# A change to a kernel

A Trainium2 kernel in Tile. Each change is traced through the code before it is run; then its result is given, and at the end why.

## The inputs

From the reference program:

~~~python
kernel_name = 'mk_gnn_resnorm_d1_gnn_r8_d3ed68'
~~~

The reference program's inputs, by name, type and shape:

~~~text
x: float32 [12500, 256]
src: int32 [212500]
dst: int32 [212500]
L0_gnn_W_gc: float32 [256, 256]
L0_gnn_b_gc: float32 [256]
L0_gnn_W_res: float32 [256, 256]
L0_gnn_b_res: float32 [256]
L0_gnn_Wg: float32 [256, 64]
L0_gnn_bg: float32 [64]
L0_gnn_w1: float32 [64, 256, 512]
L0_gnn_b1: float32 [64, 512]
L0_gnn_w2: float32 [64, 512, 256]
L0_gnn_b2: float32 [64, 256]
L0_gnn_gamma: float32 [256]
L0_gnn_beta: float32 [256]
~~~

## The kernel

This version passes the check below. Parts that the changes do not touch are left out, as marked.

~~~python
import heapq
from contextlib import ExitStack
import concourse.bass as bass
import concourse.tile as tile
from concourse import mybir
from concourse._compat import with_exitstack
F32 = mybir.dt.float32
F16 = mybir.dt.float16
BF16 = mybir.dt.bfloat16
I32 = mybir.dt.int32
U32 = mybir.dt.uint32
AF = mybir.ActivationFunctionType
ALU = mybir.AluOpType
AX = mybir.AxisListType
PSUM = bass.MemoryType.PSUM
DRAM = bass.MemoryType.DRAM
P = 128
N = 12500
D = 256
H = 512
E = 64
CAP = 1024
EPS = 1e-5
M = 212500
# ... lines 25 to 27 left out
EP = 125
EC = M // EP
# ... lines 30 to 34 left out
SW = 78
SEG = -(-EC // SW)
RK = 8
GR = 12
HG = 34
HC = HG * GR
HE = HC * P
L = 1624
NL = -(-(M - HE) // L)
UG = HG + NL
MC = UG * GR
SKIP = L - GR * P
BITS = SKIP.bit_length()
LAST = M - HE - (NL - 1) * L
assert LAST <= GR * P
ROWS = MC - (GR - -(-LAST // P))
PA = 40
# ... lines 52 to 59 stand in the diff
ET = 56
NOWHERE = 2 * NP
# ... lines 62 to 79 stand in the diff
ZR = NP - NA
TOKENS_A = [
    27, 26, 25, 24, 23, 22, 21, 20, 19, 19, 18, 18, 18, 18, 18, 18, 17, 17, 17, 16, 16, 16, 16,
    15, 15, 14, 14, 13, 13, 13, 13, 13, 12, 12, 12, 12, 12, 12, 12, 11, 11, 11, 11, 10, 10, 10,
# ... lines 84 to 93 left out
assert MOST_A <= 4 * P
WIDE = 3
RPE = CAP // P
NSLOT = E * RPE
# ... lines 98 to 104 left out
DL = D + E
# ... lines 106 to 134 left out
):
    nc = tc.nc
    V, S, T, GP = nc.vector, nc.scalar, nc.tensor, nc.gpsimd
    DVE, SP = mybir.EngineType.DVE, mybir.EngineType.SP
# ... lines 139 to 141 left out
    dram = ctx.enter_context(tc.tile_pool(name="dram", bufs=1, space=DRAM))
    const = ctx.enter_context(tc.tile_pool(name="const", bufs=1))
    h_d = dram.tile([N, D], F32, name="h_d")
# ... lines 145 to 165 left out
    tables = route.tile([P, 2, 2, NSLOT], I32)
    snd = route.tile([P, NSLOT], BF16)
    total_a = route.tile([P, E], F32)
    slot_a = route.tile([P, NSLOT], I32)
    pos_a = route.tile([P, 2, TA], I32)
# ... lines 171 to 173 left out
    exp_a = route.tile([1, 2, E], I32)
# ... lines 175 to 181 left out
    acc2 = acc.rearrange("p (h n) -> p h n", h=2)
    xs = acc.rearrange("p (t d) -> p t d", d=D)
    edge_stack = ctx.enter_context(ExitStack())
    edge = edge_stack.enter_context(tc.tile_pool(name="edge", bufs=1))
    wcat = edge.tile([P, 4, DL], F32)
    bias = edge.tile([P, DL], F32)
# ... lines 188 to 196 stand in the diff
    bad_n = edge.tile([1, 1], I32)
    def by_group(v):
        return v.rearrange("p (g r) -> p g r", r=GR)
    def hot(o, v2, n, g, lane_b):
        p = v2.shape[0]
        V.tensor_tensor(
# ... lines 203 to 205 left out
            .to_broadcast([p, g, n // 2, 2]),
            v2[:, :, None, :].to_broadcast([p, g, n // 2, 2]),
            op=ALU.is_equal,
        )
    def rsqrt(pool, o, d, tag=""):
        shape = [d.shape[0], d.shape[1]]
        r = pool.tile(shape, F32, name="rsq_r" + tag)
        S.activation(r, d, AF.Sqrt)
# ... lines 214 to 228 left out
    ps2 = sums.enter_context(tc.tile_pool(name="s_ps2", bufs=2, space=PSUM))
    ps1 = sums.enter_context(tc.tile_pool(name="s_ps1", bufs=1, space=PSUM))
    inner = sums.enter_context(ExitStack())
    one = inner.enter_context(tc.tile_pool(name="s_one", bufs=1))
    hp = inner.enter_context(tc.tile_pool(name="s_hot", bufs=5))
# ... lines 234 to 236 left out
    p_banks = [ps1.tile([P, 4 * P], F32, name=f"p{i}") for i in range(2)]
    yp_a = ps1.tile([P, 2, D], F32, name="yp_a")
    hp_a = banks[1]
    RR, RINGS, OR = 4, 5, 4
    ring_all = one.tile([P, RINGS * RR * D1], F32, name="ring")
    ring = [
# ... lines 243 to 246 left out
    line = line_stack.enter_context(tc.tile_pool(name="line", bufs=1))
    HALF = (L + 2) // 2
    raw = line.tile([P, 2 * L + 2 * HALF], F32, name="lines")
    l_src = flat[:NL, :L]
    l_dst = raw[:NL, :L].bitcast(I32)
    l_buf = raw[:NL, L : 2 * L]
# ... lines 253 to 262 left out
    def scrap_of(n):
        nonlocal scrap_at
        v = src_col[:, scrap_at : scrap_at + n]
        scrap_at += n
        assert scrap_at <= MC
        return v
    def scrap_f(n):
        nonlocal scrap_r_at
        v = rel[:, scrap_r_at : scrap_r_at + n]
        scrap_r_at += n
        assert scrap_r_at <= MC
        return v
    dst_t = raw[:EP, :EC].bitcast(I32)
    dst_pc = dst.rearrange("(p c) -> p c", c=EC)
    nc.sync.dma_start(dst_t[:112], dst_pc[:112])
    S.dma_start(dst_t[112:], dst_pc[112:])
# ... lines 279 to 281 left out
    )
    blocks = [(a, min(P, HC - a)) for a in range(0, HC, P)]
    for k, e in enumerate((src, dst)):
        for i, (a, n) in enumerate(blocks):
# ... lines 286 to 304 stand in the diff
        allow_small_or_imprecise_dtypes=True,
    )
    diff = const.tile([P, P], I32)
    GP.iota(diff, pattern=[[1, P]], base=0, channel_multiplier=-1)
    place = const.tile([P, SW], F32)
    GP.iota(
        place, pattern=[[1, SW]], base=1, channel_multiplier=0,
        allow_small_or_imprecise_dtypes=True,
    )
    part_i = const.tile([P, 1], I32)
    GP.iota(part_i, pattern=[[1, 1]], base=0, channel_multiplier=1)
    slots = const.tile([P, NSLOT], F16)
    GP.iota(
        slots, pattern=[[1, NSLOT]], base=0, channel_multiplier=0,
# ... lines 319 to 321 left out
    for b in sorted(set(TOKENS_A), reverse=True):
        n = TOKENS_A.count(b)
        GP.iota(
            from_a[:, a : a + n], pattern=[[b * TU, n]], base=sum(TOKENS_A[:a]) * TU,
            channel_multiplier=0, allow_small_or_imprecise_dtypes=True,
        )
        a += n
    for k, sizes in enumerate((TOKENS_A, TOKENS_B)):
# ... lines 330 to 337 stand in the diff
    V.tensor_copy(idents[:, P:], ident)
    ident_b = scrap_of(64).bitcast(BF16)
    V.tensor_scalar(ident_b, diff, 0.0, None, op0=ALU.is_equal)
    ones_f = const.tile([P, P], F32)
    V.memset(ones_f, 1.0)
    lane = const.tile([P, P], F32)
    V.tensor_copy(lane, lane_b)
    before = const.tile([P, P], BF16)
    V.tensor_scalar(before, diff, 0.0, None, op0=ALU.is_gt)
    below = const.tile([P, E], F32)
    V.tensor_scalar(below, diff[:, :E], 0.0, None, op0=ALU.is_lt)
# ... lines 349 to 353 left out
    V.tensor_scalar(inside, part, RAG - 0.5, None, op0=ALU.is_lt)
    back = const.tile([P, 1], F32)
    V.tensor_scalar_mul(back, part, -1.0)
    steps = const.tile([P, P], F32)
    V.tensor_scalar(steps, diff, 1.0, -0.5, op0=ALU.is_equal, op1=ALU.mult)
    V.scalar_tensor_tensor(steps, ident, 0.5, steps, op0=ALU.mult, op1=ALU.add)
    wrap = const.tile([P, P], F32)
# ... lines 361 to 371 stand in the diff
        nc.sync.dma_start(xs[:r, t0 : t0 + n], part_of(x, t0, n))
    first = [(0, 7), (ET - 7, 7)] + [(t, 7) for t in range(7, ET - 7, 7)]
    second = [(t, n) for t, n in GROUPS if t >= ET] + [(NT - 1, 1)]
    for t0, n in first:
# ... lines 376 to 378 left out
    S.activation(root_at, root_at, AF.Sqrt)
    full, last_n = HC // P, HC % P
    for k, to in enumerate((src_col, rel)):
        S.copy(f_cols[:, k, :full], g_cols[:, k, :full])
        S.copy(f_cols[:last_n, k, full], g_cols[:last_n, k, full])
# ... lines 384 to 390 stand in the diff
        channel_multiplier=0, allow_small_or_imprecise_dtypes=True,
    )
    place = place[:, :EC]
    lent_rows = [flat.bitcast(F32)[:, k * D : (k + 1) * D] for k in range(8)]
# ... lines 395 to 397 left out
    lent_rows += [bias[:, :D]]
    assert len(lent_rows) == EX and EX % RR == 0
    def place_of(c):
        if c < EA:
            return xs[:, ET + c], None
        turn_of = EX + RINGS * RR
        k = (c - EA) % turn_of if c < EA + turn_of + EX else c - EA - turn_of
        if k < EX:
            return lent_rows[k], None
        u, k = divmod(k - EX, RR)
        return ring[u % RINGS][:, k], u % RINGS
    def first_row(c):
        GP.indirect_dma_start(
            out=place_of(c)[0][:, :D],
# ... lines 412 to 428 left out
    key = raw[:EP, EC : 2 * EC]
    ends = raw[:EP, 2 * EC : 2 * EC + EC // 2].bitcast(BF16)
    by_seg = ends[:, : (SEG - 1) * SW].rearrange("p (s c) -> p s c", c=SW)
    V.memset(pos[:, :, RK:], 0)
    V.memset(bad, 0.0)
    V.scalar_tensor_tensor(key, dst_t, float(P), place, op0=ALU.mult, op1=ALU.add)
    V.tensor_tensor(ends[:, : EC - 1], dst_t[:, : EC - 1], dst_t[:, 1:], op=ALU.is_lt)
    V.memset(by_seg[:, :, SW - 1 :], 1.0)
    V.memset(ends[:, EC - 1 :], 1.0)
    V.tensor_tensor(key, key, ends, op=ALU.mult)
    for s in range(SEG):
        V.max(top8[:, s * RK : (s + 1) * RK], key[:, s * SW : min((s + 1) * SW, EC)])
# ... lines 441 to 445 left out
    of_lo = [
        raw[:, EC + i * 2 * P : EC + (i + 1) * 2 * P].bitcast(BF16) for i in range(OH)
    ]
    spread_p = [yp_a.rearrange("p a b -> p (a b)"), tab]
# ... lines 450 to 456 stand in the diff
            )
        S.activation(o, b, AF.Square, bias=back)
        S.activation(o, o, AF.Relu, bias=ones_f[:, 0:1], scale=-1.0)
# ... lines 460 to 464 left out
    V.tensor_scalar(
        some_i, top_i, 7, P - 1, op0=ALU.arith_shift_right, op1=ALU.bitwise_and
    )
    V.tensor_copy(lo2, some_i[:, :, None].to_broadcast([EP, NS, 2]))
    V.tensor_single_scalar(some_i, top_i, 14, op=ALU.arith_shift_right)
    V.tensor_copy(hi2, some_i[:, :, None].to_broadcast([EP, NS, 2]))
# ... lines 471 to 473 left out
    V.tensor_tensor(
        len2.rearrange("p (s k) b -> p s k b", k=RK),
        pos[:, :, :RK, None].to_broadcast([EP, SEG, RK, 2]),
        pos[:, :, 1:, None].to_broadcast([EP, SEG, RK, 2]),
        op=ALU.subtract,
# ... lines 479 to 481 left out
    for j in range(RK):
# ... lines 483 to 485 left out
        of_j = slice(j * SEG, (j + 1) * SEG)
        hot(o_hi, hi2[:, of_j], NT, SEG, lane_b)
        by_two = o_hi.rearrange("p k (a b) -> p k a b", b=2)
        V.tensor_tensor(
            by_two, by_two,
            len2[:, of_j, None, :].to_broadcast([EP, SEG, NT // 2, 2]), op=ALU.mult,
        )
        hot(o_lo, lo2[:, of_j], P, SEG, lane_b)
        for i in range(SEG):
            T.matmul(
# ... lines 496 to 518 stand in the diff
        S.activation(a, d, AF.Sqrt)
        V.reciprocal(a, a)
        V.tensor_mul(b, a, a)
# ... lines 522 to 531 left out
    fac = scrap_f(NE)
# ... lines 533 to 559 left out
    def check_order():
        junk = ends[:, : EC - 1]
# ... lines 562 to 565 left out
    def check_runs():
        runs = top8[:, :SEG]
# ... lines 568 to 574 left out
    def check_windows():
        junk = raw[:, 2 * EC + EC // 2 : 2 * EC + EC // 2 + HC]
        for k, (lim_of, op) in enumerate(((0.0, ALU.is_lt), (float(W), ALU.is_ge))):
# ... lines 578 to 616 left out
        for _ in range(2)
# ... lines 618 to 624 left out
    assert spot <= 4 * PW
    def weights_in():
        nc.sync.dma_start(wg_sb, wg.rearrange("(c p) o -> p c o", p=P))
        for k, (w, b) in enumerate(((w_gc, b_gc), (w_res, b_res))):
# ... lines 629 to 632 left out
        nc.sync.dma_start(b_bc[:, 0], b_gc[None, :].to_broadcast([P, D]))
        nc.sync.dma_start(b_bc[:, 1], b_res[None, :].to_broadcast([P, D]))
        nc.sync.dma_start(bg_bc, bg[None, :].to_broadcast([P, E]))
    def spans(a=0):
        return [(b, min(b + L // 4, L)) for b in range(a, L, L // 4)]
    l_w, l_b = l_src, l_buf.bitcast(I32)
    before_ = l_dst.bitcast(F32)
    fit_p = yp_a[:, 0, 0:1]
    def marking():
        ops = []
        def each(f, a=0):
            for s, e in spans(a):
# ... lines 645 to 651 stand in the diff
            V.memset(left[:, L:], 0.0)
        ops.append(first)
        ops.append(lambda: V.tensor_scalar(
            at_w, l_dst, n0_lane[:NL], 255.0, op0=ALU.subtract, op1=ALU.min
        ))
        each(lambda a, b: V.tensor_tensor(
            is_self[:, a:b], l_src[:, a:b], l_dst[:, a:b], op=ALU.is_equal
        ))
        each(lambda a, b: V.tensor_tensor(
            again[:, a:b], l_dst[:, a:b], l_dst[:, a - 1 : b - 1], op=ALU.is_equal
        ), 1)
        each(lambda a, b: V.tensor_tensor(
            again[:, a:b], is_self[:, a:b], again[:, a:b], op=ALU.mult
        ), 1)
        ops.append(lambda: V.scalar_tensor_tensor(
# ... lines 667 to 673 stand in the diff
            ))
        def fitting():
# ... lines 676 to 683 stand in the diff
            )
            V.tensor_scalar(fits[:, 0:1], fits[:, 1:2], -1.0, 1.0, op0=ALU.mult, op1=ALU.add)
            V.tensor_scalar_mul(fits[:, 1:2], fits[:, 1:2], -1.0)
        ops.append(fitting)
        ops.append(lambda: V.memset(is_self, 1.0))
        ops.append(lambda: V.tensor_tensor_scan(
            before_, is_self, left[:, :L], 0.0, op0=ALU.mult, op1=ALU.add
        ))
        ops.append(fit)
        each(lambda a, b: V.scalar_tensor_tensor(
            left[:, a:b], before_[:, a:b], SKIP + 0.5, left[:, a:b],
            op0=ALU.is_lt, op1=ALU.mult,
        ))
        each(lambda a, b: V.scalar_tensor_tensor(
            l_buf[:, a:b], left[:, a + 1 : b + 1], float(MARK), at_w[:, a:b],
            op0=ALU.mult, op1=ALU.add,
        ))
        each(lambda a, b: V.scalar_tensor_tensor(
            l_w[:, a:b], l_w[:, a:b], float(2 * MARK), l_buf[:, a:b],
# ... lines 703 to 714 left out
    def squeeze(bit, a, n, q):
        by = 1 << bit
        lo = max(a, by)
# ... lines 718 to 732 left out
    def lag_at(t):
        return min(LAG if t < CA else LAG_B, max(1, (ROWS - 10 - t) // 12))
    def at_row(c, f):
        heapq.heappush(todo, (c, len(given_at), f))
        given_at.append(c)
    def later(t, f, k=1):
        at_row(t + k * lag_at(t), f)
    queue = {"gp": [], "pp": []}
    def take(name, t, f):
        queue[name].append(f)
        if len(queue[name]) == 1:
            later(t, f)
    def give(name, t, k=0.5):
        queue[name].pop(0)
        if queue[name]:
            later(t, queue[name][0], k)
    def sync(i, on):
        tc.add_manual_dep(
            i.ins, on.ins.name,
            mybir.DependencyInfo(mybir.DependencyClass.Sync, mybir.DependencyReason.DATA),
# ... lines 753 to 758 stand in the diff
        next_turn(t)
    def next_turn(t):
        while to_turn and turning[0] < 2:
            turning[0] += 1
            to_turn.pop(0)(t)
    def free_turn(t):
        turning[0] -= 1
        next_turn(t)
    spare = flat.bitcast(F32)
    o_of, o_last, row_last = {}, {}, {}
    o_sum = edge.tile([P, 16], F32)
    p_of, s_of = {}, {}
    def one_hot(c):
        assert c < laid_to[0]
        u, j = divmod(c, OR)
        if j == 0:
# ... lines 775 to 791 stand in the diff
            i = GP.indirect_dma_start(
                out=h_row[:, :D],
                out_offset=None,
                in_=x if c < NE else h_d,
                in_offset=bass.IndirectOffsetOnAxis(ap=src_col[:, c : c + 1], axis=0),
# ... lines 797 to 836 stand in the diff
        s = s_of["s"][:, g % 2]
        p = p_of.pop(g)
        if g < HG:
            S.copy(s[:, :n], p[:, :n])
            later(t, lambda t: hold(t, lambda t: turn(g, s, t)))
            return
        S.copy(s[:, D:], p[:, D:])
        at_row(t + 1, lambda t: add_own(g, s, p, t))
    def add_own(g, s, p, t):
        V.scalar_tensor_tensor(
            s[:, :D], own_of.pop(g), s[:, D:], p[:, :D], op0=ALU.mult, op1=ALU.add
        )
        later(t, lambda t: hold(t, lambda t: turn(g, s, t)))
    def turn(g, s, t):
        q = ps2.tile([P, 4 * P], F32, name="q")
# ... lines 852 to 877 stand in the diff
            begin_nodes(t)
    def begin_nodes(t):
        ready = NT if added[0] == UG else first_node(added[0]) // P
# ... lines 881 to 904 left out
    made = set()
# ... lines 906 to 942 left out
    def nodes(t0, n, t):
# ... lines 944 to 951 left out
        def scale(t):
# ... lines 953 to 971 left out
        def begin(t):
# ... lines 973 to 1065 left out
        def ranks(t):
            for i in range(n):
# ... lines 1068 to 1071 left out
                junk = of("junk", [P, E])
# ... lines 1073 to 1109 left out
        def entries(i, k, t):
            at = two.tile([P, NSLOT], BF16, name="at", bufs=4)
# ... lines 1112 to 1114 left out
            lo = v["lo"][:r, i, k : k + 1]
# ... lines 1116 to 1134 left out
    at = 0
# ... lines 1136 to 1138 left out
        for _ in range(k):
# ... lines 1140 to 1176 left out
    def order_of(one, total, room, ord_p, exp, over, by_turns=False):
        junk, cnt, pos, perm = one([E, E]), one([E, 1]), one([E, 2]), one([E, E])
# ... lines 1179 to 1184 left out
        V.scalar_tensor_tensor(
            junk, total[:E], cnt, below[:E], op0=ALU.is_equal, op1=ALU.mult,
            accum_out=pos[:, 1:2],
# ... lines 1188 to 1194 left out
        first, to = ord_p[:, 0], [exp[:, k] for k in range(2)]
# ... lines 1196 to 1202 left out
        V.tensor_reduce(over, more, axis=AX.X, op=ALU.add)
        return junk, cnt, perm
    rank_b, to_b = (sorted_[:, k].bitcast(F32) for k in range(2))
    def pass_a(t):
        began_a[0] = True
        GP.iota(
            rank_b, pattern=[[0, E], [P, RPE]], base=0, channel_multiplier=1,
            allow_small_or_imprecise_dtypes=True,
        )
        GP.iota(
            to_b, pattern=[[CAP, E], [P, RPE]], base=2 * ZR, channel_multiplier=1,
# ... lines 1214 to 1226 left out
        junk, cnt, perm = order_of(
# ... lines 1228 to 1269 left out
        def columns(q):
            i, b, m = parts_a[q]
            if i % 4 == 0:
                _, regs["sp", i // 4] = nc.values_load_multi_w_load_instructions(
                    exp_a[0:1, 0, i : i + 4],
                    engines=[SP],
                    min_val=0,
                    max_val=E - 1,
                    skip_runtime_bounds_check_because="exp_a is an order of the experts",
# ... lines 1279 to 1345 left out
        def turn_rows(q, k0, t):
            z = ps2.tile([P, 4 * P], F32, name="q")
            by = z.rearrange("p (c n) -> p c n", c=2)
# ... lines 1349 to 1384 left out
        def hidden_a(q, j, t):
# ... lines 1386 to 1390 left out
            hp = hp_of[q, j] = hp_a[:, at : at + m]
# ... lines 1392 to 1409 left out
        def product_a(q, k, n, t):
# ... lines 1411 to 1419 left out
            ends = second_products(y, h1[:, :, k * P : k * P + n], w2, n)
# ... lines 1421 to 1477 left out
    scratch = tab[:NL].bitcast(I32)
    def squeezing():
        ops = []
        for i in range(BITS):
            for a in range(0, L, 7 * E):
                n = min(7 * E, L - a)
                ops += squeeze(i, a, n, scratch[:, :n])
        for a in range(0, GR * P, 4 * P):
            v = slice(a, a + 4 * P)
            for k, to in enumerate(l_out):
                q = (before_, l_buf)[k][:, v].bitcast(I32)
                ops += [
                    lambda v=v, q=q, k=k: V.tensor_scalar(
                        q, l_w[:, v], 9, (1 << 14) - 1,
                        op0=ALU.arith_shift_right, op1=ALU.bitwise_and,
# ... lines 1493 to 1495 left out
                    lambda v=v, q=q, to=to: S.copy(to[:, v], q),
                ]
        return ops
# ... lines 1499 to 1525 stand in the diff
        )
# ... lines 1527 to 1532 stand in the diff
    def digits(u):
        k0 = u * CK
        n = min(CK, KG - k0) * G
        s = src_t[:, k0 * G : k0 * G + n]
        dig = digs[u % 2][:, :n]
        V.tensor_single_scalar(dig, s, 7, op=ALU.arith_shift_right)
        V.tensor_copy(hi2s[u % 2][:, :n], dig[:, :, None].to_broadcast([EP, n, 2]))
    def digits_b(u):
# ... lines 1541 to 1546 left out
        V.tensor_copy(
            lo2s[u % 2][:, :m], by_g[:, :, :GD, None].to_broadcast([EP, m, GD, 2])
# ... lines 1549 to 1555 left out
    def compare_b(k):
        u, i = divmod(k, CK)
        hot(o_los[k % 2], lo2s[u % 2][:, i], P, GD, lane_p)
        for j in range(GA):
            S.activation(s_los[k % 2][:, j], lane_b[:EP], AF.Sign, bias=nbs[u % 2][:, i, j : j + 1])
# ... lines 1561 to 1575 left out
        T.matmul(deg, steps, s_sb, start=False, stop=True)
    def counted_c():
        V.tensor_scalar_max(d_out, deg, 1.0)
        V.tensor_sub(s_sb, d_out, d_in)
        V.tensor_single_scalar(s_sb, s_sb, 0.0, op=ALU.is_equal)
# ... lines 1581 to 1590 stand in the diff
    def spread(ops, a, b):
        for i, f in enumerate(ops):
            at_row(a + (b - a) * i // len(ops), lambda t, f=f: f())
    def lanes():
        by_row = scrap_of(P // 2).bitcast(BF16)
        V.tensor_copy(by_row, part.to_broadcast([P, P]))
        T.transpose(lane_p, by_row, ident_b)
    BY_DVE = 2
    for i, (t0, n) in enumerate(first):
# ... lines 1600 to 1603 left out
    for i, (t0, n) in enumerate(second):
# ... lines 1605 to 1613 left out
        at_row(max(0, 4 * u - 35), lambda t, u=u: compare_lo(u))
    for i in (0, NPW // 2):
        at_row(22, lambda t, i=i: zero_piece(i))
# ... lines 1617 to 1622 stand in the diff
    at_row(106, lambda t: weights_in())
    at_row(NE, lambda t: lanes())
    COUNT_FROM, COUNT_TO = 108, CA - 26
# ... lines 1626 to 1630 left out
        at_row(c, lambda t, k=k: compare(k))
# ... lines 1632 to 1634 left out
    for i, f in enumerate((counted, counted_b, counted_c, counted_d, counted_e)):
        at_row(COUNT_TO + 12 + 3 * i, lambda t, f=f: f())
    lays = [(j, which) for j in range(0, GR, 4) for which in range(2)]
    lay_from = HC - AHEAD - (3 * len(lays) + 4 + 4 + NL * GR // P + 6)
    spread(marking(), 108, 158)
    spread(squeezing(), 160, lay_from - 2)
    for i, (j, which) in enumerate(lays):
        at_row(lay_from + 3 * i, lambda t, j=j, w=which: hold(t, lambda t: lay(j, w, t)))
# ... lines 1643 to 1645 left out
    for i, f in enumerate((weigh_c, weigh_d, weigh_e)):
        at_row(434 + 4 * i, lambda t, f=f: f())
    def make_at(share):
        at = [(0, CA + 8), (0.24, CA + 96), (0.36, CA + 232), (1, 955)]
        for (a, r), (b, to) in zip(at, at[1:]):
            if share <= b:
                return r + (to - r) * (share - a) / (b - a)
# ... lines 1653 to 1659 stand in the diff
                look(c // 4 + 1)
                found(c // 4)
            one_hot(c)
        if c0 < NE:
            found(c0 // 4 + AHEAD // 4)
        for c in range(c0, c1):
            row(c)
            if c + MARKS < ROWS:
# ... lines 1668 to 1672 left out
        while todo:
            t, _, f = heapq.heappop(todo)
# ... lines 1675 to 1742 left out
    def cleared(pieces):
        for i in pieces:
            _, u = nc.values_load_multi_w_load_instructions(
                unfit_i[0:1, 0:1],
                engines=[SP],
                min_val=0,
                max_val=1,
                skip_runtime_bounds_check_because="unfit_i is a comparison",
# ... lines 1751 to 1754 left out
    with tc.manual_schedule(engines=EVERY):
# ... lines 1756 to 1782 left out
        V.scalar_tensor_tensor(to_b, held, 0.0, to_b, op0=ALU.is_equal, op1=ALU.mult)
        V.scalar_tensor_tensor(to_b, second, float(ZR), to_b, op0=ALU.mult, op1=ALU.add)
# ... lines 1785 to 1787 left out
    with ExitStack() as stack:
        wp = stack.enter_context(tc.tile_pool(name="w", bufs=3, reuse_waits="tile"))
        one = stack.enter_context(tc.tile_pool(name="x_one", bufs=1, reuse_waits="tile"))
        two = stack.enter_context(tc.tile_pool(name="x_two", bufs=2, reuse_waits="tile"))
        ps1 = stack.enter_context(tc.tile_pool(name="x_ps1", bufs=1, space=PSUM))
        ps2 = stack.enter_context(tc.tile_pool(name="x_ps2", bufs=2, space=PSUM))
# ... lines 1794 to 1808 left out
        def gather(at, n, of=xb_d):
# ... lines 1810 to 1831 left out
        def hidden(w1, b1, xT, m):
# ... lines 1833 to 1835 left out
            for j0 in range(0, 4, per):
                if j0 == 2:
                    yield h1
                hp = ps2.tile([P, 4 * P], F32, name="hp", bufs=3)
# ... lines 1840 to 1859 left out
        def products(w2, bb, h1, m):
            w2 = w2.rearrange("p (c d) -> p c d", d=D)
            for k in range(-(-m // P)):
                r = min(P, m - k * P)
                yp = ps2.tile([P, D], F32, name="yp")
                ends = second_products(yp, h1[:, :, k * P : k * P + r], w2, r)
# ... lines 1866 to 1869 left out
        def outputs(w2, bb, at, gate, h1, m, between=None):
# ... lines 1871 to 1889 left out
        def bring(at, i, k, of=oa_d):
# ... lines 1891 to 1917 left out
        def columns_of(i):
            _, regs["dve", i // REGS] = nc.values_load_multi_w_load_instructions(
                exp_b[0:1, 1, i : i + REGS],
                engines=[DVE],
                min_val=0,
                max_val=(E - 1) * RPE,
                skip_runtime_bounds_check_because="exp_b is an order of the experts",
            )
        def weights_of(q):
# ... lines 1927 to 1929 left out
            if i % REGS == 0:
                _, regs["sp", i // REGS] = nc.values_load_multi_w_load_instructions(
                    exp_b[0:1, 0, i : i + REGS],
                    engines=[SP],
                    min_val=0,
                    max_val=E - 1,
                    skip_runtime_bounds_check_because="exp_b is an order of the experts",
# ... lines 1937 to 2007 left out
        def next_gather():
            if gathers:
                gathers.pop(0)()
            else:
                GP.memset(one.tile([1, 1], F32, name="between"), 0.0)
        for _ in range(AT_ONCE):
# ... lines 2014 to 2025 left out
        begun, last = 0, None
        for q in range(len(parts) + 1):
# ... lines 2028 to 2054 left out
            if more:
                last = outputs(*given_b[i], table(q, 1), gate.pop(q), h1, m, next_gather)
# ... lines 2057 to 2071 left out
                at = two.tile([P, RPE], I32, name="at")
# ... lines 2073 to 2111 left out
    with ExitStack() as stack:
        one = stack.enter_context(tc.tile_pool(name="f_one", bufs=1, reuse_waits="tile"))
# ... lines 2114 to 2117 left out
        ps1 = stack.enter_context(tc.tile_pool(name="f_ps1", bufs=1, space=PSUM))
        ps2 = stack.enter_context(tc.tile_pool(name="f_ps2", bufs=5, space=PSUM))
# ... lines 2120 to 2188 left out
        base = one.tile([P, 2], F32)
# ... lines 2190 to 2196 left out
        for g, units in enumerate(sets):
# ... lines 2198 to 2206 left out
            for u in units:
# ... lines 2208 to 2223 left out
                for i in range(0, n, 2):
# ... lines 2225 to 2240 left out
                    if squared:
                        for j in range(k):
                            V.scalar_tensor_tensor(
                                z[:, i + j], q[:, 2 * j : 2 * j + 2].rearrange("p a b -> p (a b)"),
                                1.0, z[:, i + j], op0=ALU.mult, op1=ALU.add,
                                accum_out=m[:, at + i + j : at + i + j + 1],
# ... lines 2247 to 2253 left out
                if squared:
                    V.tensor_scalar_mul(m[:, of], m[:, of], -1.0 / D)
                    for i in range(n):
                        S.activation(
                            two.tile([P, D], F32, name="junk"), z[:, i], AF.Square,
                            bias=m[:, at + i : at + i + 1],
# ... lines 2260 to 2337 left out
~~~

## The check

Each version is built for the chip and then run in the instruction-level simulator with its race detector on. The run must end, and the outputs must be finite and agree with the reference within bounds. A version can fail by a data race, a semaphore race, a deadlock, NaN or inf, wrong values, a read of memory that it has not written, or a refusal by the build. The simulator fills memory that was never written with NaN and refuses most reads of bytes that still belong to an earlier tile. Tile gives a tile its slot at its first write; tiles of one tag take their slots in the order in which the code first writes them, while other ready work may be reordered; a deadlock over slots is found when the kernel is built.

## Change 1, to the kernel above

~~~diff
--- before.py
+++ after.py
@@ -52,8 +52,19 @@
 CA = PA * GR
 PW = 14 * P
 NPW = 2 * NP // PW
-W = P
 SL = 64
+WAYS = 4
+SUB = GR // WAYS
+W = P // WAYS
+UW = UG * WAYS
+HW = HG * WAYS
+L_PART = SUB * P + 64 // WAYS
+LAST_ROWS = ROWS - (UG - 1) * GR
+ORDER = [e % WAYS * SUB + e // WAYS for e in range(GR)]
+ORDER_LAST = sorted(range(LAST_ROWS), key=lambda r: (r % SUB, r // SUB))
+def row_of(c):
+    g, e = divmod(c, GR)
+    return (ORDER_LAST if g == UG - 1 else ORDER)[e]
 NE = 104
 EA = 40
 EX = 16
@@ -62,18 +73,19 @@
 BEHIND = (1 << 14) - 1
 MARK = 256
 SHIFT = 23
-H_STEP = (GR * P * N << 8) // M
+H_STEP = (SUB * P * N << 8) // M
 L_STEP = (L * N << 8) // M
+K_STEP = (L_PART * N << 8) // M
 L_FROM = HE * N // M
 D1 = D + 1
-def center(g):
+def center(g, k):
     if g < HG:
-        return (H_STEP * g) >> 8
-    return L_FROM + ((L_STEP * (g - HG)) >> 8)
-def first_node(g):
-    return min(max(center(g) - SL, 0), N - W)
-def last_node(g):
-    return min(center(g) + SL, N - W)
+        return (H_STEP * (g * WAYS + k)) >> 8
+    return L_FROM + ((L_STEP * (g - HG) + K_STEP * k) >> 8)
+def first_node(g, k=0):
+    return min(max(center(g, k) - SL, 0), N - W)
+def last_node(g, k):
+    return min(center(g, k) + SL, N - W)
 TU = 16
 TA = 52
 NA = TA * P
@@ -188,9 +200,9 @@
     src_col = edge.tile([P, MC], I32)
     rel = edge.tile([P, MC], F32)
     mark = edge.tile([P, NL * GR], BF16)
-    n0_row = edge.tile([1, UG], I32)
-    n0_b = edge.tile([P, UG], F32)
-    bad = edge.tile([P, 10], F32)
+    n0_row = edge.tile([1, UW], I32)
+    n0_b = edge.tile([P, UW], F32)
+    bad = edge.tile([P, 12], F32)
     fits = edge.tile([P, 2], F32)
     n0_lane = edge.tile([P, 1], F32)
     unfit_i = edge.tile([1, 1], I32)
@@ -286,19 +298,26 @@
             (S, nc.sync)[k].dma_start(
                 g_cols[:n, k, i], e[a * P : (a + n) * P].rearrange("(p c) -> p c", c=P)
             )
-    scrap = mark.bitcast(I32)
-    begin, cen = scrap[:1, :UG], scrap[:1, UG : 2 * UG]
-    lim = scrap[:1, 2 * UG : 4 * UG].bitcast(F32).rearrange("p (k g) -> p k g", k=2)
+    limits_i = line.tile([1, 2 * UW], I32, name="limits_i")
+    limits_f = line.tile([1, 2 * UW], F32, name="limits_f")
+    begin, cen = limits_i[:, :UW], limits_i[:, UW:]
+    lim = limits_f.rearrange("p (k g) -> p k g", k=2)
     nc.sync.dma_start(
-        begin[:, :HG], dst[:HE].rearrange("(a g r) -> a g r", a=1, r=GR * P)[:, :, 0]
+        begin[:, :HW], dst[:HE].rearrange("(a g r) -> a g r", a=1, r=SUB * P)[:, :, 0]
     )
-    nc.sync.dma_start(
-        begin[:, HG : UG - 1],
-        dst[HE : HE + (NL - 1) * L].rearrange("(a g r) -> a g r", a=1, r=L)[:, :, 0],
-    )
-    nc.sync.dma_start(
-        begin[:, UG - 1 :], dst[M - LAST : M - LAST + 1].rearrange("(a g) -> a g", a=1)
-    )
+    def begin_in():
+        nc.sync.dma_start(
+            begin[:, HW : UW - WAYS].rearrange("p (g k) -> p g k", k=WAYS),
+            dst[HE : HE + (NL - 1) * L].rearrange("(a g r) -> a g r", a=1, r=L)[
+                :, :, : (WAYS - 1) * L_PART + 1 : L_PART
+            ],
+        )
+        for k in range(WAYS):
+            a = min(M - LAST + k * L_PART, M - 1)
+            nc.sync.dma_start(
+                begin[:, UW - WAYS + k : UW - WAYS + k + 1],
+                dst[a : a + 1].rearrange("(a g) -> a g", a=1),
+            )
     lane_b = const.tile([P, P], BF16)
     GP.iota(
         lane_b, pattern=[[1, P]], base=0, channel_multiplier=0,
@@ -330,8 +349,11 @@
         for b in set(sizes):
             a, n = sizes.index(b), sizes.count(b)
             GP.memset(room[:, k, a : a + n], float(b * TU))
-    GP.iota(cen[:, :HG], pattern=[[H_STEP, HG]], base=0, channel_multiplier=0)
-    GP.iota(cen[:, HG:], pattern=[[L_STEP, NL]], base=L_FROM << 8, channel_multiplier=0)
+    GP.iota(cen[:, :HW], pattern=[[H_STEP, HW]], base=0, channel_multiplier=0)
+    GP.iota(
+        cen[:, HW:].rearrange("p (g k) -> p g k", k=WAYS), pattern=[[L_STEP, NL], [K_STEP, WAYS]],
+        base=L_FROM << 8, channel_multiplier=0,
+    )
     idents = const.tile([P, 2 * P], F32)
     ident = idents[:, :P]
     V.tensor_scalar(ident, diff, 0.0, None, op0=ALU.is_equal)
@@ -361,11 +383,10 @@
     V.tensor_scalar(wrap, diff, float(1 - P), 0.5, op0=ALU.is_equal, op1=ALU.mult)
     V.tensor_add(steps, steps, wrap)
     V.memset(total, 0.0)
-    zero = hp.tile([P, OR, W], F32, name="o")
+    zero = line.tile([P, 4 * P], F32, name="zero")
     GP.memset(zero, 0.0)
-    zero = zero.rearrange("p a b -> p (a b)")
-    for a in range(0, PW, OR * W):
-        n = min(OR * W, PW - a)
+    for a in range(0, PW, 4 * P):
+        n = min(4 * P, PW - a)
         nc.sync.dma_start(acc_d[0][:, a : a + n], zero[:, :n])
     def x_in(t0, n):
         r = rows(t0)
@@ -384,7 +405,10 @@
         q = ps2.tile([P, 4 * P], F32, name="q")
         for i, (a, n) in enumerate(blocks):
             T.transpose(q[:, a : a + n], f_cols[:n, k, i], ident[:n, :n])
-        S.copy(to[:, :HC], q[:, :HC])
+        S.copy(
+            to[:, :HC].rearrange("p (g r k) -> p g r k", r=SUB, k=WAYS),
+            q[:, :HC].rearrange("p (g k r) -> p g r k", r=SUB, k=WAYS),
+        )
     place = rel[:EP, MC - (SEG * SW) // 2 :].bitcast(BF16)
     GP.iota(
         place.rearrange("p (s c) -> p s c", c=SW), pattern=[[0, SEG], [1, SW]], base=1,
@@ -450,7 +474,7 @@
     def compare_lo(v):
         b, o = spread_p[v % 2], of_lo[v % OH]
         for j in range(4):
-            c = 4 * v + j
+            c = (4 * v + j) // GR * GR + row_of(4 * v + j)
             T.matmul(
                 b[:, j * P : (j + 1) * P], ident_b[:, c : c + 1].to_broadcast([P, P]), lo_b,
                 start=True, stop=True,
@@ -496,23 +520,41 @@
                 deg0, o_lo[:, i], o_hi[:, i],
                 start=j + i == 0, stop=j == RK - 1 and i == SEG - 1,
             )
-    V.tensor_single_scalar(cen, cen, 8, op=ALU.arith_shift_right)
-    V.tensor_scalar(lim[:, 0], cen, float(-SL), 0.0, op0=ALU.add, op1=ALU.max)
-    V.tensor_scalar_min(lim[:, 0], lim[:, 0], float(N - W))
-    V.tensor_scalar(lim[:, 1], cen, float(SL), float(N - W), op0=ALU.add, op1=ALU.min)
-    V.tensor_tensor(lim[:, 0], begin, lim[:, 0], op=ALU.max)
-    V.tensor_tensor(lim[:, 0], lim[:, 0], lim[:, 1], op=ALU.min)
-    V.tensor_copy(n0_row, lim[:, 0])
+    def limit(v):
+        lo, hi_ = lim[:, 0, v], lim[:, 1, v]
+        V.tensor_single_scalar(cen[:, v], cen[:, v], 8, op=ALU.arith_shift_right)
+        V.tensor_scalar(lo, cen[:, v], float(-SL), 0.0, op0=ALU.add, op1=ALU.max)
+        V.tensor_scalar_min(lo, lo, float(N - W))
+        V.tensor_scalar(hi_, cen[:, v], float(SL), float(N - W), op0=ALU.add, op1=ALU.min)
+        V.tensor_tensor(lo, begin[:, v], lo, op=ALU.max)
+        V.tensor_tensor(lo, lo, hi_, op=ALU.min)
+        V.tensor_copy(n0_row[:, v], lo)
+    def spread_limits(v, t):
+        q = ps2.tile([P, 4 * P], F32, name="q")[:, : v.stop - v.start]
+        T.matmul(q, ones_f[0:1], lim[:, 0, v], start=True, stop=True)
+        at_row(t + 4, lambda t: limits_spread(v, q, t))
+    def limits_spread(v, q, t):
+        V.tensor_copy(n0_b[:, v], q)
+        lines = n0_b[:, v].rearrange("p (g k) -> p g k", k=WAYS)
+        V.tensor_tensor(
+            lines[:, :, 1:], lines[:, :, 1:],
+            lines[:, :, :1].to_broadcast([P, NL, WAYS - 1]), op=ALU.subtract,
+        )
+        free_turn(t)
+    of_rows, of_lines = slice(0, HW), slice(HW, UW)
+    limit(of_rows)
     n0_p = ps2.tile([P, 4 * P], F32, name="q")
-    T.matmul(n0_p[:, :UG], ones_f[0:1], lim[:, 0], start=True, stop=True)
+    T.matmul(n0_p[:, :HW], ones_f[0:1], lim[:, 0, of_rows], start=True, stop=True)
     src_hi = scrap_f(NE).bitcast(I32)
     hi = scrap_f(NE)
     V.tensor_single_scalar(src_hi, src_col[:, :NE], 7, op=ALU.arith_shift_right)
     V.tensor_copy(hi, src_hi)
-    V.tensor_copy(n0_b, n0_p[:, :UG])
+    V.tensor_copy(n0_b[:, :HW], n0_p[:, :HW])
+    by_part = rel[:, :HC].rearrange("p (g r k) -> p g r k", r=SUB, k=WAYS)
     V.tensor_sub(
-        by_group(rel[:, :HC]), by_group(rel[:, :HC]),
-        n0_b[:, :HG, None].to_broadcast([P, HG, GR]),
+        by_part, by_part,
+        n0_b[:, :HW].rearrange("p (g k) -> p g k", k=WAYS)[:, :, None, :]
+        .to_broadcast([P, HG, SUB, WAYS]),
     )
     V.tensor_scalar_max(d_in, deg0, 1.0)
     def weight(o, d, a, b):
@@ -645,7 +687,7 @@
                 ops.append(lambda s=s, e=e: f(s, e))
         def first():
             V.scalar_tensor_tensor(
-                l_buf[:, :NL], n0_b[:NL, HG:UG], 1.0, ident[:NL, :NL],
+                l_buf[:, :NL], n0_b[:NL, HW::WAYS], 1.0, ident[:NL, :NL],
                 op0=ALU.mult, op1=ALU.mult, accum_out=n0_lane[:NL],
             )
             V.memset(left[:, 0:1], 0.0)
@@ -667,7 +709,7 @@
             left[:, 1:L], is_self[:, :-1], 0.5, again[:, 1:],
             op0=ALU.is_lt, op1=ALU.mult, accum_out=n_left[:NL],
         ))
-        for i, (lim_of, op) in enumerate(((0.0, ALU.is_lt), (float(W), ALU.is_ge))):
+        for i, (lim_of, op) in enumerate(((0.0, ALU.is_lt), (float(P), ALU.is_ge))):
             ops.append(lambda i=i, lim_of=lim_of, op=op: V.tensor_scalar(
                 is_self, at_w, lim_of, None, op0=op, op1=ALU.add,
                 accum_out=bad[:NL, 2 + i : 3 + i],
@@ -676,8 +718,8 @@
             V.tensor_single_scalar(
                 bad[: NL - 1, 4:5], n_left[: NL - 1], SKIP - 0.5, op=ALU.is_lt
             )
-            V.tensor_reduce(bad[:, 8:9], bad[:, :8], axis=AX.X, op=ALU.add)
-            T.matmul(fit_p, ones_f, bad[:, 8:9], start=True, stop=True)
+            V.tensor_reduce(bad[:, 10:11], bad[:, :10], axis=AX.X, op=ALU.add)
+            T.matmul(fit_p, ones_f, bad[:, 10:11], start=True, stop=True)
         def fit():
             V.tensor_scalar(
                 fits[:, 1:2], fit_p, float(LAST - L), 0.0, op0=ALU.add, op1=ALU.is_gt
@@ -753,6 +795,10 @@
             reason="one wait for several",
         )
     laid_to = [HC]
+    MARKED = 42 * GR
+    lanes_p = [b[:, 4 * P - W :] for b in p_banks]
+    for v in lanes_p:
+        V.tensor_copy(v, lane[:, :W])
     turning, to_turn = [0], []
     def hold(t, f):
         to_turn.append(f)
@@ -775,17 +821,17 @@
             o_of[u] = hp.tile([P, OR, W], F32, name="o")
         if c < NE:
             o_last[u] = V.tensor_scalar(
-                o_of[u][:, j], lane, rel[:, c : c + 1], fac[:, c : c + 1],
+                o_of[u][:, j], lane[:, :W], rel[:, c : c + 1], fac[:, c : c + 1],
                 op0=ALU.is_equal, op1=ALU.mult,
             )
-        else:
-            o_last[u] = V.tensor_scalar(
-                o_of[u][:, j], lane, rel[:, c : c + 1], None,
-                op0=ALU.is_equal, op1=ALU.add, accum_out=o_sum[:, c % 16 : c % 16 + 1],
+        elif j == 0:
+            n = min(OR, ROWS - c)
+            assert c + n <= laid_to[0]
+            o_last[u] = V.tensor_tensor(
+                o_of[u][:, :n], lanes_p[c // GR % 2][:, None].to_broadcast([P, n, W]),
+                rel[:, c : c + n, None].to_broadcast([P, n, W]), op=ALU.is_equal,
             )
     def row(c):
-        g, j = divmod(c, GR)
-        last = j == GR - 1 or c == ROWS - 1
         u, k = divmod(c, RR)
         h_row, turn_of = place_of(c)
         if c >= EA + EX:
@@ -797,40 +843,46 @@
             )
             if k == 0 and turn_of in row_last:
                 sync(i, row_last.pop(turn_of))
-        n = D
-        if g >= HG:
-            n = D1
+        g, j = divmod(c, GR)
         if j == 0:
             p_of[g] = p_banks[g % 2][:, :D1]
             own(g)
-        v, m = divmod(c, OR)
+        if k == RR - 1 or c == ROWS - 1:
+            for to in range(c - k, c + 1):
+                add_row(g, to)
+            del o_of[u]
+            if k == RR - 1 and turn_of is not None:
+                row_last[turn_of] = row_last.pop("last")
+        if j == GR - 1 or c == ROWS - 1:
+            later(c, lambda t: out_of(g, D1 if g >= HG else D, t), 0.5)
+    assert RR == OR and GR % RR == 0
+    def add_row(g, c):
+        n = D1 if g >= HG else D
+        r = row_of(c)
+        k = r // SUB
+        ends = r % SUB == SUB - 1 or g == UG - 1 and r == LAST_ROWS - 1
+        u, m = divmod(c, OR)
         i = T.matmul(
-            p_of[g][:, :n], o_of[v][:, m], h_row[:, :n], start=j == 0, stop=last
+            p_of[g][k * W : (k + 1) * W, :n], o_of[u][:, m], place_of(c)[0][:, :n],
+            start=r % SUB == 0, stop=ends,
         )
         if m == 0:
-            sync(i, o_last.pop(v))
-        if m == OR - 1:
-            del o_of[v]
-        if k == RR - 1 and turn_of is not None:
-            row_last[turn_of] = i
-        if last:
-            later(c, lambda t: out_of(g, n, t), 0.5)
-    own_of, own_begins = {}, {}
+            sync(i, o_last.pop(u))
+        row_last["last"] = i
+    own_of = {}
     def own(g):
         if g < HG:
             return
-        if (g - HG) % 4 == 0:
-            n = min(4, UG - g)
-            own_begins["from"] = g
-            _, own_begins["n0"] = nc.values_load_multi_w_load_instructions(
-                n0_row[0:1, g : g + n],
-                engines=[SP],
-                min_val=0,
-                max_val=N - W,
-                skip_runtime_bounds_check_because="n0_row is clamped where it is made",
-            )
+        _, n0 = nc.values_load_multi_w_load_instructions(
+            n0_row[0:1, g * WAYS : (g + 1) * WAYS],
+            engines=[SP],
+            min_val=0,
+            max_val=N - W,
+            skip_runtime_bounds_check_because="n0_row is clamped where it is made",
+        )
         own_of[g] = spare[:, g % 3 * D : (g % 3 + 1) * D]
-        nc.sync.dma_start(own_of[g], h_d[bass.ds(own_begins["n0"][g - own_begins["from"]], W)])
+        for k in range(WAYS):
+            nc.sync.dma_start(own_of[g][k * W : (k + 1) * W], h_d[bass.ds(n0[k], W)])
     def out_of(g, n, t):
         if g % 2 == 0:
             s_of["s"] = sp2.tile([P, 2, D1], F32, name="s")
@@ -852,26 +904,25 @@
         for h in range(2):
             T.transpose(q[:, h * P : (h + 1) * P], s[:, h * P : (h + 1) * P], ident)
         later(t, lambda t: to_nodes(g, q, t))
-    begins = {}
     begun, added, started, nodes_go = [0], [0], [-100], [False]
     BETWEEN = 12
     def to_nodes(g, q, t):
-        if g % 4 == 0:
-            n = min(4, UG - g)
-            _, r = nc.values_load_multi_w_load_instructions(
-                n0_row[0:1, g : g + n],
-                engines=[DVE],
-                min_val=0,
-                max_val=N - W,
+        _, r = nc.values_load_multi_w_load_instructions(
+            n0_row[0:1, g * WAYS : (g + 1) * WAYS],
+            engines=[DVE],
+            min_val=0,
+            max_val=N - W,
+            skip_runtime_bounds_check_because="n0_row is clamped where it is made",
+        )
+        for k in range(WAYS if g < UG - 1 else -(-LAST_ROWS // SUB)):
+            n0 = nc.s_assert_within(
+                r[k], first_node(g, k), last_node(g, k),
                 skip_runtime_bounds_check_because="n0_row is clamped where it is made",
             )
-            begins["at"] = g, r
-        n0 = nc.s_assert_within(
-            begins["at"][1][g - begins["at"][0]], first_node(g), last_node(g),
-            skip_runtime_bounds_check_because="n0_row is clamped where it is made",
-        )
-        m = acc2[:, :, bass.ds(n0, W)]
-        V.tensor_add(m, q[:, : 2 * P].rearrange("p (h n) -> p h n", h=2), m)
+            m = acc2[:, :, bass.ds(n0, W)]
+            V.tensor_add(
+                m, q[:, : 2 * P].rearrange("p (h k n) -> p h k n", h=2, k=WAYS)[:, :, k], m
+            )
         free_turn(t)
         added[0] = g + 1
         if nodes_go[0]:
@@ -1499,27 +1550,37 @@
     def lay(j, which, t):
         v = l_out[which]
         q = ps2.tile([P, 4 * P], F32, name="q").rearrange("p (a b) -> p a b", b=P)
-        for i in range(4):
-            T.transpose(
-                q[:, i, :NL], v[:, (j + i) * P : (j + i + 1) * P], ident[:NL, :NL]
-            )
+        for i, r in enumerate(ORDER[j : j + 4]):
+            T.transpose(q[:, i, :NL], v[:, r * P : (r + 1) * P], ident[:NL, :NL])
         at_row(t + 4, lambda t: laid(j, which, q, t))
     def laid(j, which, q, t):
-        to = by_group((src_col, rel)[which][:, HC:])[:, :, j : j + 4].rearrange("p g a -> p a g")
-        if which == 0:
-            S.activation(to, q[:, :, :NL], AF.Copy, scale=fits[:, 0:1])
-            free_turn(t)
-        else:
-            S.activation(
-                to, q[:, :, :NL], AF.Identity, scale=fits[:, 0:1], bias=fits[:, 1:2]
-            )
-            free_turn(t)
-            if j == GR - 4:
-                for i in range(0, NL * GR, 4 * P):
-                    at_row(t + 4 + i // P, lambda t, i=i: marks(i))
+        to = by_group((src_col, rel)[which][:, HC:])
+        ends = [
+            (to[:, : NL - 1, j : j + 4].rearrange("p g a -> p a g"), q[:, :, : NL - 1])
+        ]
+        runs = []
+        for i, r in enumerate(ORDER[j : j + 4]):
+            if r < LAST_ROWS:
+                e = ORDER_LAST.index(r)
+                if runs and runs[-1][0] + runs[-1][2] == e and runs[-1][1] + runs[-1][2] == i:
+                    runs[-1][2] += 1
+                else:
+                    runs.append([e, i, 1])
+        for e, i, n in runs:
+            ends.append((to[:, NL - 1, e : e + n], q[:, i : i + n, NL - 1]))
+        for a, b in ends:
+            if which == 0:
+                S.activation(a, b, AF.Copy, scale=fits[:, 0:1])
+            else:
+                S.activation(a, b, AF.Identity, scale=fits[:, 0:1], bias=fits[:, 1:2])
+        free_turn(t)
+        if which and j == GR - 4:
+            for i in range(0, NL * GR, MARKED):
+                at_row(t + 4 + i // P, lambda t, i=i: marks(i))
+            at_row(t + 8 + NL * GR // P, lambda t: check_lines())
     def marks(i):
         c = HC + i
-        n = min(4 * P, MC - c)
+        n = min(MARKED, ROWS - c)
         laid_to[0] = c + n
         V.tensor_single_scalar(
             mark[:, i : i + n], rel[:, c : c + n], MARK - 0.5, op=ALU.is_gt
@@ -1527,6 +1588,33 @@
         V.scalar_tensor_tensor(
             rel[:, c : c + n], mark[:, i : i + n], float(-MARK), rel[:, c : c + n],
             op0=ALU.mult, op1=ALU.add,
+        )
+        g0, g1 = i // GR, min((i + n) // GR, NL - 1)
+        by = n0_b[:, HW:].rearrange("p (g k) -> p g k", k=WAYS)
+        v = rel[:, HC + g0 * GR : HC + g1 * GR].rearrange(
+            "p (g r k) -> p g r k", r=SUB, k=WAYS
+        )[:, :, :, 1:]
+        V.tensor_tensor(
+            v, v, by[:, g0:g1, None, 1:].to_broadcast([P, g1 - g0, SUB, WAYS - 1]),
+            op=ALU.subtract,
+        )
+        if c + n == ROWS:
+            for e, r in enumerate(ORDER_LAST):
+                if r >= SUB:
+                    e += (UG - 1) * GR
+                    V.tensor_scalar(
+                        rel[:, e : e + 1], rel[:, e : e + 1], by[:, NL - 1, r // SUB :][:, :1],
+                        None, op0=ALU.subtract,
+                    )
+    def check_lines():
+        v = rel[:, HC:ROWS]
+        junk = raw[:, : ROWS - HC]
+        V.tensor_scalar(
+            junk, v, 0.0, None, op0=ALU.is_lt, op1=ALU.add, accum_out=bad[:, 8:9]
+        )
+        V.tensor_single_scalar(junk, v, float(P), op=ALU.is_lt)
+        V.scalar_tensor_tensor(
+            junk, v, float(W), junk, op0=ALU.is_ge, op1=ALU.mult, accum_out=bad[:, 9:10]
         )
     deg, deg_s = (b[:, :NT] for b in banks)
     lane_p = tab[:, 7 * E :].bitcast(BF16)
@@ -1581,10 +1669,10 @@
         V.tensor_scalar(
             s_sb, s_sb, 0.5, None, op0=ALU.is_lt, op1=ALU.add, accum_out=bad[:, 5:6]
         )
-        V.tensor_reduce(bad[:, 8:9], bad[:, :8], axis=AX.X, op=ALU.add)
+        V.tensor_reduce(bad[:, 10:11], bad[:, :10], axis=AX.X, op=ALU.add)
     bad_p = banks[1][:1, 2 * P : 2 * P + 1]
     def counted_d():
-        T.matmul(bad_p, ones_f[:, 0:1], bad[:, 8:9], start=True, stop=True)
+        T.matmul(bad_p, ones_f[:, 0:1], bad[:, 10:11], start=True, stop=True)
     def counted_e():
         V.tensor_scalar_add(bad_n, bad_p, float(LAST - L))
         V.tensor_scalar(unfit_i, bad_p, float(LAST - L), 0.0, op0=ALU.add, op1=ALU.is_gt)
@@ -1617,6 +1705,9 @@
     for i, f in enumerate((check_runs, check_order, check_windows)):
         at_row(60 + 10 * i, lambda t, f=f: f())
     at_row(EA + 2 * EX + RINGS * RR + 1, lambda t: lines_in())
+    at_row(46, lambda t: begin_in())
+    at_row(84, lambda t: limit(of_lines))
+    at_row(88, lambda t: hold(t, lambda t: spread_limits(of_lines, t)))
     at_row(98, lambda t: src_in())
     for i in (1, NPW // 2 + 1, 2, NPW // 2 + 2):
         at_row(104, lambda t, i=i: zero_piece(i))
@@ -1653,7 +1744,8 @@
     MARKS = 8
     def lay_marks(c):
         if c >= HC and c % RR == 0:
-            S.copy(ring[place_of(c)[1]][:, :, D], mark[:, c - HC : c - HC + RR])
+            n = min(RR, ROWS - c)
+            S.copy(ring[place_of(c)[1]][:, :n, D], mark[:, c - HC : c - HC + n])
     def go(c0, c1):
         for c in range(c0, c0 + AHEAD):
             if c < NE and c % 4 == 0:
~~~

### Trace

1. Inventory, in diff order.
 - Constants: WAYS, SUB, W, row orders, `center(g, k)`, `first_node`, `last_node`.
 - `n0_row`, `n0_b` grow to UW; `bad` to 12 columns.
 - `begin`/`cen`/`lim` move from `mark` to `limits_i`, `limits_f` in pool `line`; `begin_in` at row 46; new iota for `cen`; `zero` moves from tag "o" to `line`.
 - Transposed columns stored as (g r k); `compare_lo` goes through `row_of`.
 - `limit`, `spread_limits`, `limits_spread` (one "q" tile).
 - `first()` stride, P bound, `bad` sum column 10.
 - `lanes_p` in columns 480:512 of p0, p1; one-hot of four rows per instruction.
 - `row`/`add_row`: M=32 matmuls at four partition offsets, issued four at a time.
 - `own`, `to_nodes`: four windows. `lay`/`laid`/`marks`/`check_lines`; `lay_marks` length.

2. Numbers. SUB=3, W=32, HC=408, HE=52224. NL=ceil(160276/1624)=99, UG=133, UW=532, HW=136, MC=1596. LAST=160276-159152=1124, nine rows, ROWS=1593, LAST_ROWS=9. ORDER=0,3,6,9,1,4,7,10,2,5,8,11. ORDER_LAST=0,3,6,1,4,7,2,5,8. L_PART=400.

3. Do the asserted bounds match the data? `iota` gives H_STEP·i with i=4g+k, and `center` shifts H_STEP·(4g+k). The line part gives (L_FROM<<8)+L_STEP·g+K_STEP·k, at most about 3.2M, exact in fp32; shifting equals `center`. `limit` clamps to center-64..center+64 and N-W=12468, the same as `first_node`/`last_node`. The `s_assert_within` ranges hold.

4. `begin_in`: destination [1,98,4]; source stop 3·400+1=1201 with step 400 gives 0,400,800,1200, so [1,98,4]. The last line uses min(M-1124+400k, M-1), always inside. All 532 columns are written: 136 early, 392, then 4. `limit(of_lines)` at row 84 reads after row 46, and Tile orders the DMA before it.

5. `spread_limits`: q is [128,396], under 512 fp32, from K=1 operands. It goes through `hold` and ends in `free_turn`, so at most two "q" tiles are held. `limits_spread` comes about row 92; `first()` reads `n0_b[:NL, HW::WAYS]` (99 columns, k=0, still absolute) from 108. That order is safe.

6. Column order. The copy puts source (g k r) into (g r k): column 12g+4r'+k holds row 3k+r', which is ORDER[e]. `compare_lo` selects partition `c//GR*GR + row_of`; the largest for c≤103 is 96+10=106, beyond NE. Is `lo_b` filled there? `ident_b[:, c:c+1].to_broadcast([P, P])` contracts 128 partitions, and block 0 of HC has 128 rows, so the row exists. Its creation is left out.

7. Four accumulation groups in one bank: `start=r % SUB == 0` for r=0,3,6,9 goes to partitions 0,32,64,96. Could one start clear another's bits? By the Trainium skill's PSUM page a starting matmul clears the bank only on the quadrants it writes, and groups in different quadrants are independent. M=32 exactly fills one. Part k receives rows 3k, 3k+1, 3k+2 in rising columns, with stop on the third. The group is right.

8. First trip: c=0..3, at k=3 four matmuls r=0,3,6,9, all starting. c=11 issues r=2,5,8,11, then `out_of`. Last: c=1584..1587 gives 0,3,6,1; 1588..1591 gives 4,7,2,5; c=1592 has k=0 but `c == ROWS - 1`, so r=8 is added alone. Quadrant 3 keeps group 130's finite data, since 132 and 130 share bank 0; `to_nodes` loops over ceil(9/3)=3 parts and leaves it out. No unwritten bytes there.

9. `lanes_p` shares banks with `p_of`. DVE reads columns 480:512 while PE writes within 0:257 of that bank: a collision? The Trainium skill's PSUM page says disjoint columns still collide. The lane view belongs to the same tile as `p_of`, and Tile serializes same-bank accesses of two engines within a tensor, in code order. It costs waits. Starts clear bits, not data, so lane values stay, and the matmul width D1=257 never reaches 480. Operands: one PSUM, one SBUF input, legal for VectorE. The write `V.tensor_copy(v, lane[:, :W])` precedes all reads.

10. Slots of tag "o": do later matmuls hold a slot too long? A unit's first write happens at a multiple of four. If it reuses the current unit's slot, the old code would also have needed the unissued matmuls 4u+1..4u+3. Likely the slot belongs to an older unit, whose four matmuls are already issued at its k=3. AHEAD's value is left out. Ring reuse: `row_last.pop("last")` at k=3 is the fourth matmul of that ring, and the gather at k=0 syncs on it. The wait remains sufficient.

11. One-hot readiness: `assert c + n <= laid_to[0]`. `lay_from` lies 41 rows before HC-AHEAD; the last lay starts at +15, `laid` at +19, marks at +23,+26,+30 for i=0,504,1008. The counts are 504,504,177, ending at 1593. `check_lines` is at +36. Small `hold` delays fit.

12. `laid`, last line: runs are [0,0,3], [3,0,3], [6,0,3], covering nine columns; the three beyond ROWS are not written. Readers: `marks` stops at ROWS, `lay_marks` takes min(RR, ROWS-c)=1 at 1592, one-hot takes min(OR, ROWS-c)=1. None reaches column 1593.

13. `marks`: third piece g0=84, g1=min(98,98), view [P,14,3,3]; the last line's rows r≥3 are subtracted one column at a time with `by[:, NL-1, r//SUB:][:, :1]`, a [P,1] fp32 scalar. Every k>0 column is corrected exactly once.

14. Do real edges fit 32 nodes? A row part has 384 edges, about 23 nodes. A line part begins at squeezed 384k, raw about 408k, later than the sampled 400k, and spans about 24 to 26 nodes. Padding stays at 255 less at most about 80, above 128, so it neither matches nor counts. An outlier sets `bad` 8 or 9; that is before `counted_c` near row 472, which sums columns 0..9, and the kernel has its unfit path. The last line's k=2 clamps to 12468 and still covers 12499.

15. `check_lines` junk is raw[:, :1185], inside the `l_dst`/`before_` columns, dead after squeezing as far as printed. The closing of `line_stack` is left out.

16. `to_nodes`: q as (h k n)[:, :, k] is [P,2,32], matching acc2's window; four in-place adds in sequence on DVE, overlaps tracked. `own` fills all four 32-row blocks before `add_own` reads 128 partitions. `begin_nodes` uses `first_node(g, 0)`, the lowest window start.

17. Space: two limit tiles 8512 B, `zero` 2048, `n0_*` about 3200, less 7680 for "o": about +6 KB. The total cannot be formed from the printed lines.

18. Weighing: no printed line gives a certain fault. The riskiest new access is the lane read in a bank under accumulation, closed by both views coming from the tile `p_banks[i]` with disjoint columns. Remaining doubts are SBUF space and the pool's closing point. The forecast is a pass.

Verdict before the run: it passes the check (chance of passing: 71 in 100).

### Result

The version passed the check.

## Why change 1 passed

A near version read memory that it had not written, or went out of bounds:

~~~text
RuntimeError: Attempt to read data for sbuf tensor mark_99 (id: 28) accessed memory that's partially uninitialized
~~~

From that version to this one:

~~~diff
--- before.py
+++ after.py
@@ -1745,5 +1745,6 @@
     def lay_marks(c):
         if c >= HC and c % RR == 0:
-            S.copy(ring[place_of(c)[1]][:, :, D], mark[:, c - HC : c - HC + RR])
+            n = min(RR, ROWS - c)
+            S.copy(ring[place_of(c)[1]][:, :n, D], mark[:, c - HC : c - HC + n])
     def go(c0, c1):
         for c in range(c0, c0 + AHEAD):
~~~

The easiest place to break was the ragged end of `mark`. The tile has NL·GR = 1188 columns. In this version only `marks` writes it, and `n = min(MARKED, ROWS - c)` ends the last piece at ROWS = 1593: 1593 − 408 = 1185 columns are written, and 1185 to 1187 never are. Before the change `marks` itself covered them, because it used `min(4 * P, MC - c)` with MC = 1596.

`lay_marks` runs where `c % RR == 0`, the last time at c = 1592. The near version read `mark[:, c - HC : c - HC + RR]`, columns 1184 to 1187, of which only 1184 was written. That fits the message, which names `mark_99` and "partially uninitialized"; the exact copy is inferred from the only line that differs. `n = min(RR, ROWS - c)` gives n = 1 there, so the read is column 1184 alone and the ring receives one mark, which is all the single remaining row needs.

The rule comes from the checker: most reads of never-written bytes are refused, this copy's among them. The arithmetic comes from the code.

The trace in hindsight. The decisive step is 12: it lists the readers past ROWS and gives `lay_marks` "min(RR, ROWS-c)=1 at 1592", the very line the near version lacks. Step 18 named another access, the lane read in p0/p1, as riskiest.

Step 14's "raw about 408k" is an estimate. A squeeze spread evenly gives 384·1624/1536 = 406 per part, and a line with more than SKIP = 88 removable entries gives more, since only the first 88 are removed. Either value is later than the sampled 400k.

The pass settles the doubts on SBUF space (steps 17 and 18) and the tag "o" slots (step 10, AHEAD left out), both decided at the build, and, for the simulator, the doubt on the life of `raw` and `line` (step 15, closing left out). Step 6 also leaned on an unprinted `lo_b`. The bank ordering in step 9 ran clean there; on a chip it was not run.

To carry over. When a change shortens the written extent of a tile from a padded end to the true end, recount every fixed-width block read at the last trip, and check whether an earlier writer had been covering the tail.
